# A change to a kernel

A Trainium2 kernel in raw Bass. Each change is traced through the code before it is run; then its result is given, and at the end why.

## The inputs

From the reference program:

~~~python
kernel_name = 'mk_prb_d1_jaxref_r8_9fe5c6'
~~~

The reference program's inputs, by name, type and shape:

~~~text
L0_attn_x: float32 [32, 256, 128]
L0_attn_Wq: float32 [128, 128]
L0_attn_bq: float32 [128]
L0_attn_Wk: float32 [128, 128]
L0_attn_bk: float32 [128]
L0_attn_Wv: float32 [128, 128]
L0_attn_bv: float32 [128]
L0_attn_Wo: float32 [128, 128]
L0_attn_bo: float32 [128]
L0_attn_Wt: float32 [128, 1]
L0_attn_bt: float32 [1]
L0_attn_Wg: float32 [128, 128]
L0_attn_bg: float32 [128]
L0_ffn_weight: float32 [128, 128]
~~~

## The kernel

This version passes the check below. Parts that the changes do not touch are left out, as marked.

~~~python
from contextlib import ExitStack
import concourse.bass as bass
from concourse import mybir
P = 128
F32 = mybir.dt.float32
BF16 = mybir.dt.bfloat16
F16 = mybir.dt.float16
I32 = mybir.dt.int32
ALU = mybir.AluOpType
ACT = mybir.ActivationFunctionType
AX = mybir.AxisListType
B, S, D = 32, 256, 128
H, DH = 16, 8
KEEP = S // 4
T = S // P
HH = H // 2
PARTS = 3
STACK = PARTS * PARTS * DH
ROWS = STACK + PARTS
VW = PARTS * DH + 1
EPS_LN = 1e-5
NORM_FLOOR = 1e-12
Q_SCALE = 0.25
# ... lines 24 to 29 left out
RING_V = 7
# ... lines 31 to 33 left out
ROOT_BITS = float(0x5F3759DF)
CREDIT = 1
DMA_CREDIT = 16
N_STACK_DMA = 2 * PARTS * PARTS
OFFSET = {"ln": 2, "front": 1, "c0": 0, "c1": -1, "c2": -2, "c3": -3, "f": -4, "back": -5}
SETS = 5
FIRST, LAST = -2, B + 4
STEADY = (5, B - 2)
STEPS = 8
SLOT = {"c0": 0, "c3": 1, "c1": 2, "t": 0, "f": 0, "c2": 1, "v": 2, "x": 2}
TURN = (7, 3)
def static(i):
    return isinstance(i, int)
def on(stage, i):
    return not static(i) or 0 <= i + OFFSET[stage] < B
def prev(i):
    return i - 1 if static(i) else i
def sets_on(i, g):
# ... lines 52 to 64 stand in the diff
        self.sem, self.per, self.unit, self.credit = sem, per, unit, credit
    def at(self, i, k):
        if static(i):
            n = sum(self.per(j) for j in range(FIRST, i)) + k
            return n * self.unit + self.credit
        base = sum(self.per(j) for j in range(FIRST, STEADY[0]))
        full = self.per(STEADY[0])
        return i * (full * self.unit) + ((base - STEADY[0] * full + k) * self.unit + self.credit)
def build(nc, x, Wq, bq, Wk, bk, Wv, bv, Wo, bo, Wt, bt, Wg, bg, Wf, same_head, head_pick, out):
    ctx = ExitStack()
    with ctx:
# ... lines 76 to 81 left out
        ident = sb("ident", [P, P])
# ... lines 83 to 86 left out
        w_ffn = sb("w_ffn", [P, D])
        w_o = sb("w_o", [P, D])
        wt_col = sb("wt_col", [P, 1])
        wt_wide = sb("wt_wide", [P, P])
# ... lines 91 to 95 left out
        neg_half = sb("neg_half", [P, 4 * H])
# ... lines 97 to 99 left out
        one_bf = sb("one_bf", [P, 1], BF16)
# ... lines 101 to 105 left out
        mv = sb("mv", [P, T, 2])
        var_eps = sb("var_eps", [P, T])
        rstd0 = sb("rstd0", [P, T])
        rstd_t = sb("rstd_t", [P, T])
        rstd = sb("rstd", [P, T])
        xn = sb("xn", [P, T, D])
        xnT = sb("xnT", [P, S])
        xsum = sb("xsum", [P, 1])
        qkvg = sb("qkvg", [P, T, 4 * D])
        sq = sb("sq", [P, T, 2 * D])
        norm2 = sb("norm2", [P, T * 2 * H])
        inv0 = sb("inv0", [P, T * 2 * H])
        inv_t = sb("inv_t", [P, T * 2 * H])
        inv = sb("inv", [P, T * 2 * H])
        qkn = sb("qkn", [P, T, 2 * D])
        kn_bf = sb("kn_bf", [P, T, D], BF16)
        rest = sb("rest", [P, 2 * S])
        parts = sb("parts", [P, PARTS, 2 * S], BF16)
        v_rest = sb("v_rest", [P, T, D])
        gate_e = sb("gate_e", [P, T, D])
# ... lines 126 to 138 left out
        v_parts = sb("v_parts", [P, RING_V, T, H, VW], BF16)
        base_r = sb("base_r", [P, RING_V, T, D])
        gate_r = sb("gate_r", [P, RING_V, T, D])
# ... lines 142 to 177 left out
        thrT = [sb(f"thrT{f}", [SETS * PARTS * HH, S], BF16) for f in range(2)]
# ... lines 179 to 190 left out
        attn = sb("attn", [P, T, D])
        attnT = sb("attnT", [P, S])
        mix = sb("mix", [P, T, D])
        res = sb("res", [P, T, D])
        slot = [psum(f"slot{k}", 2) for k in range(3)]
# ... lines 196 to 198 left out
        s_const, s_ident, s_pset, s_setup, s_wfT, s_wsign = (sem(n) for n in ("s_const", "s_ident", "s_pset", "s_setup", "s_wfT", "s_wsign"))
        front = lambda n=1: (lambda i: n * on("front", i))
        ln = lambda n=1: (lambda i: n * on("ln", i))
        back = lambda n=1: (lambda i: n * on("back", i))
# ... lines 203 to 205 left out
        def csig(name, per, unit=1, credit=0):
            return Count(sem(name), per, unit, credit)
        full = [csig(f"s_full{k}", njobs(k)) for k in range(3)]
# ... lines 209 to 222 left out
        s_rden = csig("s_rden", lambda i: on("f", prev(i)) + on("f", i))
        s_attn = csig("s_attn", lambda i: on("f", prev(i)) + on("f", i))
        s_attn_saved = csig("s_attn_saved", back(), 16, DMA_CREDIT)
        half_on = lambda i: any(on(c, i) for c in ("c0", "c1", "c2", "c3"))
# ... lines 227 to 236 stand in the diff
        s_xsum = csig("s_xsum", front())
        s_qkvg = csig("s_qkvg", front(2))
        s_sq = csig("s_sq", front())
        s_gexp = csig("s_gexp", front())
        s_base = csig("s_base", front())
        s_tz = csig("s_tz", front())
# ... lines 243 to 245 left out
        s_part0 = csig("s_part0", front(2))
        s_rest = csig("s_rest", front(2))
        s_part1 = csig("s_part1", front())
        s_vp1 = csig("s_vp1", front())
        s_vparts = csig("s_vparts", front())
        s_parts = csig("s_parts", front())
        s_stack = csig("s_stack", front(N_STACK_DMA), 16, DMA_CREDIT)
        s_gram = csig("s_gram", front(2))
# ... lines 254 to 260 stand in the diff
        s_out = csig("s_out", back(), 16, DMA_CREDIT)
        s_dchain = sem("s_dchain")
        s_pchain = sem("s_pchain")
        flag_head = mask_a[0][0:1].rearrange("p a t s -> p (a t s)").bitcast(I32)[:, 0:B * H]
# ... lines 265 to 280 left out
        def wait(eng, c, i, k):
            value = c.at(i, k)
            if not static(value) or value > 0:
                eng.wait_ge(c.sem, value)
# ... lines 285 to 291 left out
        def wait_full(eng, i, g, job):
            wait(eng, full[SLOT[job]], i, slot_index(i, g, job) + 1)
        def readers(name, i, g):
# ... lines 295 to 298 left out
            if name == "f":
                return [(s_probs, g + 1)]
            if name == "v":
# ... lines 302 to 310 stand in the diff
                ii = i - back_by if static(i) else i
                for gg in range(STEPS):
                    for j in jobs(ii, gg):
                        if back_by == 0 and (gg, j) == (g, job):
                            break
                        if SLOT[j] == SLOT[job]:
                            before.append((gg, j))
                    else:
                        continue
                    break
                if before:
                    gg, j = before[-1]
                    for c, k in readers(j, ii, gg):
                        if static(i):
                            wait(eng, c, ii, k)
                        else:
                            wait(eng, c, i, k - back_by * c.per(STEADY[0]))
                    return
                if static(i) and ii <= FIRST:
                    return
# ... lines 331 to 344 left out
            def wait(self, but=0):
                if self.n > but:
                    self.eng.wait_ge(self.sem, self.n - but)
            def add(self, ins):
                self.n += 1
                ins.then_inc(self.sem, 1)
# ... lines 351 to 368 left out
                            end()
                    finish(b)
                    end()
# ... lines 372 to 378 stand in the diff
            for n, v in enumerate((bq, bk, bv, bg)):
                sp.dma_start(bias_all[:, n * D:(n + 1) * D],
                             v.rearrange("(a d) -> a d", a=1).broadcast_to([P, D])).then_inc(s_const, 16)
# ... lines 382 to 390 left out
            def rows(i, g):
                f = TURN.index(g)
# ... lines 393 to 408 stand in the diff
                    sp.dma_start(x_in[:, :, :], x_v[i + 2]).then_inc(s_x.sem, 16)
                if on("front", i):
                    r = ring(sp, i, 1, RING_S)
                    for a in range(PARTS):
                        for b in range(PARTS):
                            r0 = (a * PARTS + b) * DH
                            for dst, part, c0 in ((q_stack, a, 0), (k_stack, b, S)):
                                if (a, b, c0) == (0, 0, 0):
                                    wait(sp, s_parts, i, 1)
                                sp.dma_start(dst[r0:r0 + DH, bass.ds(r * (H * S), H * S)].rearrange("d (h s) -> d h s", h=H),
                                             parts[:, part, c0:c0 + S]).then_inc(s_stack.sem, 16)
# ... lines 420 to 431 left out
                sp.wait_ge(x_sems["parts"], 1)
# ... lines 433 to 448 left out
        def _(pe):
            for c in s_counted:
                pe.sem_inc(c.sem, CREDIT)
            pe.wait_ge(s_const, 16 * N_CONST)
# ... lines 453 to 458 stand in the diff
                    if on(st, i):
                        rq[st] = ring(pe, i, OFFSET[st], RING_S)
                def operand(stack, st, h, c, n, rows=ROWS):
                    return stack[0:rows, bass.ds(rq[st] * (H * S) + (h * S + c), n)]
                def scores(st, g):
                    if not on(st, i):
                        return
                    if g in (0, 4):
                        if st == "c0":
# ... lines 468 to 474 stand in the diff
                            h = 2 * g + hh
                            mm = pe.matmul(slot[SLOT[st]][:, hh * 512 + kt * S:hh * 512 + (kt + 1) * S],
                                           operand(k_stack, st, h, kt * P, P), operand(q_stack, st, h, 0, S), start=True, stop=True)
                    mm.then_inc(full[SLOT[st]].sem, 1)
                def count(mask, col, j, g):
                    s = g % 4
                    for hh in range(2):
                        for qt in range(T):
                            c = (j * T + qt) * HH + 2 * s + hh
                            for kt in range(T):
                                mm = pe.matmul(p_cnt[:, c:c + 1], mask[:, hh, kt, qt * P:(qt + 1) * P], col, start=(kt == 0), stop=(kt == T - 1))
# ... lines 486 to 491 left out
                def select(g, hh):
# ... lines 493 to 500 left out
                    for qt in range(T):
                        pe.matmul(p_sel[:, qt * S:(qt + 1) * S], operand(q_stack, "c3", h, qt * P, P, STACK),
                                  operand(k_stack, "c3", h, 0, S, STACK), start=True, stop=False, skip_group_check=True)
                        for kt in range(T):
                            mm = pe.matmul(p_sel[:, qt * S + kt * P:qt * S + (kt + 1) * P], m[:, hh, kt, qt * P:(qt + 1) * P],
                                           neg_ident[:, :], start=False, stop=True, skip_group_check=True)
                    mm.then_inc(s_sel.sem, 1)
                def values(g):
# ... lines 509 to 512 left out
                    wait(pe, s_plo, i, g + (1 if on("f", prev(i)) else 0) if g else 1)
                    wait_free(pe, i, g, "v")
                    for hh in range(2):
                        for qt in range(T):
                            n = 0
                            for pr in (p_hi, p_lo):
                                for kt in range(T):
                                    mm = pe.matmul(slot[SLOT["v"]][:, (hh * T + qt) * VW:(hh * T + qt + 1) * VW],
                                                   pr[gp % 2][:, hh, kt, qt * P:(qt + 1) * P],
                                                   v_parts[:, bass.ds(rv, 1), kt, 2 * gp + hh, :], start=(n == 0), stop=(n == 3))
                                    n += 1
                    mm.then_inc(full[SLOT["v"]].sem, 1)
                def extra(g):
# ... lines 526 to 554 stand in the diff
                        for c in range(2):
                            for t in range(T):
                                pe.transpose(px[:, (c * T + t) * P:(c * T + t + 1) * P], qkn[:, t, c * D:(c + 1) * D], ident[:, :])
                        for t in range(T):
# ... lines 559 to 571 stand in the diff
                            mm = pe.matmul(px[:, t * P:(t + 1) * P], attnT[:, t * P:(t + 1) * P], w_o[:, :], start=True, stop=True)
                    mm.then_inc(full[SLOT["x"]].sem, 1)
                def turn(g):
                    if "t" not in jobs(i, g):
                        return
                    wait(pe, s_thr, i, 1 + (1 if g == TURN[0] and sets_on(i, TURN[1]) else 0))
                    wait_free(pe, i, g, "t")
                    pt = slot[SLOT["t"]][:, :].bitcast(BF16)
                    n = SETS * PARTS * HH
                    for qt in range(T):
                        mm = pe.transpose(pt[0:n, qt * P:(qt + 1) * P], thr_parts[:, qt, :, :, :].rearrange("p s c h -> p (s c h)"), ident_bf[:, :])
# ... lines 583 to 604 stand in the diff
            pe.matmul(p_cnt[0:1, :], ones_col[:, :], bad_all[:, :, :].rearrange("p b h -> p (b h)"), start=True,
                      stop=True).then_inc(x_sems["flags"], 1)
            section_end(pe, "pe")
            def prepare(b):
                pe.wait_ge(x_sems["xn"], 1)
                for t in range(T):
                    mm = pe.transpose(x_tr[:, t * P:(t + 1) * P], xn[:, t, :], ident[:, :])
                mm.then_inc(x_sems["xT"], 1)
                pe.wait_ge(x_sems["xnT"], 1)
                for t in range(T):
                    pe.matmul(x_proj[t], xnT[:, t * P:(t + 1) * P], w_all[:, :], start=True, stop=True).then_inc(x_sems["proj"], 1)
                pe.wait_ge(x_sems["xsum"], 1)
                pe.matmul(p_cnt[:, 32:33], wt_wide[:, :], xsum[:, :], start=True, stop=True).then_inc(x_sems["z"], 1)
                pe.wait_ge(x_sems["qkn"], 2)
                for c in range(2):
                    for t in range(T):
                        mm = pe.transpose(x_tr[:, (c * T + t) * P:(c * T + t + 1) * P], qkn[:, t, c * D:(c + 1) * D], ident[:, :])
                mm.then_inc(x_sems["qkT"], 1)
            def head(h):
# ... lines 624 to 626 left out
                for t in range(T):
                    pe.wait_ge(x_sems["probs"], t + 1)
                    for j in range(T):
                        mm = pe.transpose(x_prT[t][:, j * P:(j + 1) * P], probs[:, 1, t, j * P:(j + 1) * P], ident[:, :])
# ... lines 631 to 634 left out
                        pe.wait_ge(x_sems["attn"], t)
# ... lines 636 to 654 left out
        def _(act):
# ... lines 656 to 658 left out
            def body(i):
                fr, bk = on("front", i), on("back", i)
                rf = ring(act, i, -4, RING_V) if on("f", i) else None
                r_next = ring(act, i, 1, RING_V) if fr else None
                def sign(j, g):
                    if not on(C[j], i):
                        return
                    wait(act, s_counted[j], i, g)
                    wait_full(act, i, g, C[j])
                    act.activation(mask_a[j][:, :, :, :].rearrange("p a t s -> p (a t s)"), slot[SLOT[C[j]]][:, :],
                                   ACT.Sign).then_inc(s_mask[j].sem, 1)
                def copy_counts(g):
# ... lines 671 to 679 left out
                    act.copy(cnt[g // 4][:, lo:hi, :, :].rearrange("p c t h -> p (c t h)"),
                             p_cnt[:, lo * T * HH:hi * T * HH]).then_inc(s_cnt.sem, 1)
# ... lines 682 to 739 stand in the diff
            def prepare(b):
                act.wait_ge(x_sems["xT"], 1)
                act.copy(xnT[:, :], x_tr[:, 0:S]).then_inc(x_sems["xnT"], 1)
                act.wait_ge(x_sems["qkvg"], 2)
                act.activation(gate_e[:, :, :], qkvg[:, :, 3 * D:4 * D], ACT.Exp, scale=-1.0).then_inc(x_sems["gexp"], 1)
                act.wait_ge(x_sems["tz"], 1)
                act.activation(temp_w[:, 1:2], temp_w[:, 0:1], ACT.Exp, scale=-1.0).then_inc(x_sems["texp"], 1)
                act.wait_ge(x_sems["qkT"], 1)
                act.mul(rest[:, 0:S], x_tr[:, 0:S], Q_SCALE).then_inc(x_sems["rest"], 1)
                act.copy(rest[:, S:2 * S], x_tr[:, S:2 * S]).then_inc(x_sems["rest"], 1)
# ... lines 750 to 761 left out
        def _(dve):
# ... lines 763 to 766 left out
            dve.wait_ge(s_pset, 1)
# ... lines 768 to 772 left out
            dve.tensor_copy(wt_wide[:, :], wt_col[:, 0:1].broadcast_to([P, P])).then_inc(s_setup, 1)
            def body(i):
                fr, bk = on("front", i), on("back", i)
                chain = Chain(dve, s_dchain)
                r_next = ring(dve, i, 1, RING_V) if fr else None
                r_back = ring(dve, i, -5, RING_V) if bk else None
# ... lines 779 to 839 stand in the diff
                                          inv[:, t * 2 * H:(t + 1) * 2 * H].rearrange("p (c h a) -> p c h a", c=2, a=1).broadcast_to([P, 2, H, DH]),
                                          ALU.mult).then_inc(s_qkn.sem, 1)
# ... lines 842 to 853 left out
                    if (g, pos) == (4, 3):
                        chain.wait()
                        dve.reciprocal(escale_r[:, bass.ds(r_next, 1)], temp_w[:, 4:5]).then_inc(s_escale.sem, 1)
# ... lines 857 to 880 stand in the diff
                    if (g, pos) == (6, 1):
                        wait(dve, s_mom, i, 2)
                        chain.add(dve.tensor_reduce(mom2[:, :, :], prod.rearrange("p t (d h) -> p t h d", d=DH), AX.X, ALU.add))
# ... lines 884 to 899 left out
                    if (g, pos) == (6, 4):
                        chain.wait()
                        chain.add(dve.tensor_tensor(dev[:], devz[:], var[:], ALU.mult))
                        wait(dve, s_thr, i, 1 if sets_on(i, TURN[1]) else 0)
                        chain.wait()
# ... lines 905 to 925 stand in the diff
                        chain.wait()
                        for t in range(T):
                            ins = dve.tensor_scalar(xn[:, t, :], x_in[:, t, :], mv[:, t, 0:1], rstd[:, t:t + 1], ALU.subtract, ALU.mult)
# ... lines 929 to 935 stand in the diff
                        wait(dve, s_ytaken, i, 1)
                        chain.add(dve.tensor_tensor(mix[:, :, :], mix[:, :, :], at(gate_r, r_back), ALU.mult))
                    if (g, pos) == (7, 3):
                        chain.wait()
                        wait(dve, s_out, i, 0)
                        dve.tensor_tensor(res[:, :, :], mix[:, :, :], at(base_r, r_back), ALU.add).then_inc(s_res.sem, 1)
                def piece(g, pos):
                    if fr:
                        front_piece(g, pos)
                    if on("ln", i):
                        norm_piece(g, pos)
                    if bk:
                        back_piece(g, pos)
# ... lines 949 to 955 left out
                for g in range(STEPS):
# ... lines 957 to 959 left out
                        dve.tensor_scalar(mask_d[g % 2][:, :, :, :].rearrange("p a t s -> p (a t s)"), slot[SLOT["c3"]][:, :], 0.0, None,
                                          ALU.is_ge).then_inc(s_dmask.sem, 1)
# ... lines 962 to 967 left out
                    if on("f", i if g else prev(i)):
# ... lines 969 to 972 left out
                        elif g == 0 and (not static(i) or "v" in jobs(i - 1, 7)):
                            wait(dve, full[SLOT["v"]], i, 0)
# ... lines 975 to 978 left out
                    if on("f", i):
                        wait(dve, s_plo, i, g + on("f", prev(i)))
# ... lines 981 to 984 left out
                    piece(g, 3)
                    if on("c3", i):
# ... lines 987 to 993 stand in the diff
                            wait(dve, s_attn, i, 0)
                        if g == 5:
                            wait(dve, s_attn, i, on("f", prev(i)))
                        wait_full(dve, i, g, "v")
                        hp = 2 * (gp % 4)
                        dve.tensor_copy(av[gp // 4][:, :, hp:hp + 2, :].rearrange("p q h v -> p h q v"),
                                        slot[SLOT["v"]][:, 0:2 * T * VW].rearrange("p (h q v) -> p h q v", h=2, q=T)).then_inc(s_av.sem, 1)
# ... lines 1001 to 1006 stand in the diff
            section_end(dve, "dve")
            dve.wait_ge(x_sems["flags"], 1)
# ... lines 1009 to 1030 left out
                dve.wait_ge(x_sems["rstd0"], 1)
# ... lines 1032 to 1041 left out
                dve.wait_ge(x_sems["xnT"], 1)
                dve.tensor_reduce(xsum[:, :], xnT[:, :], AX.X, ALU.add).then_inc(x_sems["xsum"], 1)
                for t in range(T):
                    dve.wait_ge(x_sems["proj"], t + 1)
                    dve.tensor_tensor(qkvg[:, t, :], x_proj[t], bias_all[:, :], ALU.add).then_inc(x_sems["qkvg"], 1)
                dve.wait_ge(x_sems["z"], 1)
                dve.tensor_scalar(temp_w[:, 0:1], p_cnt[:, 32:33], 1.0 / S, bias_t[:, 0:1], ALU.mult, ALU.add).then_inc(x_sems["tz"], 1)
                dve.wait_ge(x_sems["sq"], 1)
                link(dve.tensor_reduce(norm2[:, :], sq[:, :, :].rearrange("p t (c d) -> p (t c) d", d=DH), AX.X, ALU.add))
                dve.tensor_scalar(norm2[:, :], norm2[:, :], NORM_FLOOR ** 2, None, ALU.max).then_inc(x_sems["norm2"], 1)
# ... lines 1052 to 1057 left out
                dve.wait_ge(x_sems["norm2"], 1)
# ... lines 1059 to 1062 left out
                dve.wait_ge(x_sems["qkvg"], 2)
# ... lines 1064 to 1096 left out
                                      ALU.mult).then_inc(x_sems["attn"], 1)
# ... lines 1098 to 1107 left out
        def _(pool):
# ... lines 1109 to 1127 left out
            def body(i):
# ... lines 1129 to 1140 left out
                def normalise(f, ii, k):
                    if not on("f", ii):
                        return
                    wait(pool, s_rden, i, k)
                    if f == 0:
                        wait(pool, s_attn_saved, i, 1 if on("back", i) else 0)
                        wait(pool, s_aTc, i, 1 if on("back", i) else 0)
                    a = av[f]
                    tt(av_s[:], a[:, :, :, 0:DH], a[:, :, :, DH:2 * DH], ALU.add)
                    tt(av_t[:], av_s[:], a[:, :, :, 2 * DH:3 * DH], ALU.add)
                    chain.wait()
                    pool.tensor_tensor(attn[:, :, f * HH * DH:(f + 1) * HH * DH].rearrange("p t (h d) -> p t h d", h=HH), av_t[:],
                                       rden[f][:, :, :].rearrange("p t (h a) -> p t h a", a=1).broadcast_to([P, T, HH, DH]),
                                       ALU.mult).then_inc(s_attn.sem, 1)
# ... lines 1155 to 1253 left out
                if sets_on(i, TURN[1]):
                    wait(pool, s_thrT, i, 0)
# ... lines 1256 to 1258 left out
                if on("front", i):
                    r = ring(pool, i, 1, RING_V)
                    vp = lambda k: v_parts[:, bass.ds(r, 1), :, :, k * DH:(k + 1) * DH].rearrange("p r t h d -> p (r t) h d")
                    vr = v_rest[:, :, :].rearrange("p t (h d) -> p t h d", h=H)
                    wait(pool, s_vp1, i, 1)
                    tt(vr, qkvg[:, :, 2 * D:3 * D].rearrange("p t (h d) -> p t h d", h=H), vp(0), ALU.subtract)
# ... lines 1265 to 1281 stand in the diff
                pool.drain()
                pool.wait_ge(s_done, len(s_go))
                pool.sem_clear(s_done)
# ... lines 1285 to 1290 left out
            def prepare(b):
                pool.wait_ge(x_sems["var"], 1)
                pool.tensor_tensor(rstd0[:, :], var_eps[:, :], neg_half[:, 0:T], ALU.pow).then_inc(x_sems["rstd0"], 1)
                pool.wait_ge(x_sems["qkvg"], 2)
                pool.tensor_tensor(sq[:, :, :], qkvg[:, :, 0:2 * D], qkvg[:, :, 0:2 * D], ALU.mult).then_inc(x_sems["sq"], 1)
                pool.wait_ge(x_sems["norm2"], 1)
                pool.tensor_tensor(inv0[:, :], norm2[:, :], neg_half[:, :], ALU.pow).then_inc(x_sems["inv0"], 1)
                pool.wait_ge(x_sems["rest"], 2)
# ... lines 1299 to 1303 left out
                pool.tensor_copy(parts[:, PARTS - 1, :], rest[:, :]).then_inc(x_sems["parts"], 1)
# ... lines 1305 to 1311 left out
def kernel(**inputs):
# ... lines 1313 to 1318 left out
    for name in _INS:
        a = _np.ascontiguousarray(inputs[name])
        arrays[f"in_{name}"] = a
        args.append(nc.dram_tensor(f"in_{name}", a.shape, _mybir.dt.from_np(a.dtype), kind="ExternalInput").ap())
# ... lines 1323 to 1325 left out
    for name, a in shapes.items():
        arrays[name] = a
        args.append(nc.dram_tensor(name, a.shape, _mybir.dt.float32, kind="ExternalInput").ap())
    args.append(nc.dram_tensor("out_0", (B, S, D), _mybir.dt.float32, kind="ExternalOutput").ap())
# ... lines 1330 to 1332 left out
~~~

## The check

Each version is built for the chip and then run in the instruction-level simulator with its race detector on. The run must end, and the outputs must be finite and agree with the reference within bounds. A version can fail by a data race, a semaphore race, a deadlock, NaN or inf, wrong values, a read of memory that it has not written, or a refusal by the build. The simulator fills memory that was never written with NaN and refuses most reads of bytes that still belong to an earlier tile.

## Change 1, to the kernel above

~~~diff
--- before.py
+++ after.py
@@ -52,13 +52,14 @@
     first = 1 if g == TURN[0] else 0
     return [s for s in range(SETS) if not static(i) or 0 <= i + first - s < B]
 def jobs(i, g):
-    out = [name for name in ("c0", "c3", "c1", "f", "c2") if on(name, i)]
+    out = [name for name in ("c0", "c3") if on(name, i)]
+    if (g in (1, 2, 3, 5, 6) and on("front", i)) or (g in (4, 7) and on("back", i)):
+        out.append("x")
+    if g in TURN and sets_on(i, g):
+        out.append("t")
+    out += [name for name in ("f", "c1", "c2") if on(name, i)]
     if on("f", i if g else prev(i)):
         out.append("v")
-    if g in TURN and sets_on(i, g):
-        out.append("t")
-    if (g in (0, 1, 2, 4, 5) and on("front", i)) or (g in (2, 6) and on("back", i)):
-        out.append("x")
     return out
 class Count:
     def __init__(self, sem, per, unit=1, credit=0):
@@ -227,10 +228,9 @@
         s_cnt = csig("s_cnt", lambda i: 2 * half_on(i), credit=CREDIT)
         s_thr = csig("s_thr", turns)
         s_thrT = csig("s_thrT", turns)
-        s_rows = [csig(f"s_rows{f}", (lambda g: lambda i: len(sets_on(i, g)))(TURN[f]), 16, DMA_CREDIT) for f in range(2)]
+        s_rows = [[csig(f"s_rows{f}_{k}", (lambda g, k: lambda i: k in sets_on(i, g))(TURN[f], k), 16, DMA_CREDIT) for k in range(SETS)]
+                  for f in range(2)]
         s_x = csig("s_x", ln(), 16)
-        s_var = csig("s_var", ln())
-        s_rstd0 = csig("s_rstd0", ln())
         s_xn = csig("s_xn", ln())
         s_shift = csig("s_shift", front())
         s_xnT = csig("s_xnT", front())
@@ -254,7 +254,7 @@
         s_mom = csig("s_mom", front(2))
         s_t0 = csig("s_t0", front(2))
         s_escale = csig("s_escale", front())
-        s_gate = csig("s_gate", front())
+        s_gate = csig("s_gate", front(2))
         s_aTc = csig("s_aTc", back())
         s_ytaken = csig("s_ytaken", back())
         s_res = csig("s_res", back(), credit=CREDIT)
@@ -302,9 +302,8 @@
                 return [(s_av, g + on("f", prev(i)))]
             if name == "t":
                 return [(s_thrT, 1 + (1 if g == TURN[0] and sets_on(i, TURN[1]) else 0))]
-            fr, bk = on("front", i), on("back", i)
-            return {0: [(s_xnT, 1)], 1: [(s_qkvg, 2)], 2: [(s_tz, 1)] * fr + [(s_aTc, 1)] * bk,
-                    4: [(s_part0, 2), (s_rest, 2), (s_gram, 2)], 5: [(s_mom, 2)], 6: [(s_ytaken, 1)]}[g]
+            return {1: [(s_xnT, 1)], 2: [(s_qkvg, 2)], 3: [(s_base, 1), (s_tz, 1)], 4: [(s_aTc, 1)],
+                    5: [(s_part0, 2), (s_rest, 2), (s_gram, 2)], 6: [(s_mom, 2)], 7: [(s_ytaken, 1)]}[g]
         def wait_free(eng, i, g, job):
             before = []
             for back_by in range(0, 4):
@@ -372,7 +371,7 @@
         block = ctx.enter_context(nc.Block())
         @block.sync
         def _(sp):
-            for c in (s_out, s_stack, s_attn_saved, s_rows[0], s_rows[1]):
+            for c in (s_out, s_stack, s_attn_saved, *s_rows[0], *s_rows[1]):
                 sp.sem_inc(c.sem, DMA_CREDIT)
             for n, w in enumerate((Wq, Wk, Wv, Wg)):
                 sp.dma_start(w_all[:, n * D:(n + 1) * D], w).then_inc(s_const, 16)
@@ -393,16 +392,18 @@
                 active = sets_on(i, g)
                 if not active:
                     return
-                for s in active:
+                for s in (0, 3, 4, 1, 2):
+                    if s not in active:
+                        continue
                     r = ring(sp, i, (1 if g == TURN[0] else 0) - s, RING_S)
                     wait(sp, s_thrT, i, 1 + (1 if g == TURN[0] and sets_on(i, TURN[1]) else 0))
                     sp.dma_start(q_stack[STACK:ROWS, bass.ds(r * (H * S) + f * HH * S, HH * S)].rearrange("r (h s) -> r h s", h=HH),
-                                 thrT[f][s * PARTS * HH:(s + 1) * PARTS * HH, :]).then_inc(s_rows[f].sem, 16)
+                                 thrT[f][s * PARTS * HH:(s + 1) * PARTS * HH, :]).then_inc(s_rows[f][s].sem, 16)
             def body(i):
+                rows(i, 3)
                 if on("back", i):
                     wait(sp, s_attn, i, 1)
                     sp.dma_start(attn_dram[i - 5], attn[:, :, :].rearrange("p t d -> p (t d)")).then_inc(s_attn_saved.sem, 16)
-                rows(i, 3)
                 if on("ln", i):
                     if on("front", i):
                         wait(sp, s_base, i, 1)
@@ -453,6 +454,7 @@
             pe.wait_ge(s_ident, 1)
             pe.transpose(slot[0][:, 0:P], w_ffn_raw[:, :], ident[:, :]).then_inc(s_wfT, 1)
             pe.wait_ge(s_setup, 2)
+            pe.wait_ge(s_pset, 3)
             def body(i):
                 rq = {}
                 for st in ("c0", "c1", "c2", "c3", "f"):
@@ -468,7 +470,8 @@
                             if g == 0:
                                 wait(pe, s_stack, i, 0)
                         f = g // 4
-                        wait(pe, s_rows[f], i, 0 if f == 0 else len(sets_on(i, TURN[1])))
+                        k = ("c0", "c1", "c2", "c3", "f").index(st)
+                        wait(pe, s_rows[f][k], i, 0 if f == 0 else int(k in sets_on(i, TURN[1])))
                     wait_free(pe, i, g, st)
                     for hh in range(2):
                         for kt in range(T):
@@ -526,29 +529,28 @@
                     if "x" not in jobs(i, g):
                         return
                     px = slot[SLOT["x"]]
-                    fr, bk = on("front", i), on("back", i)
-                    if g == 0:
+                    if g == 1:
                         wait(pe, s_xn, i, 0)
                         wait_free(pe, i, g, "x")
                         for t in range(T):
                             mm = pe.transpose(px[:, t * P:(t + 1) * P], xn[:, t, :], ident[:, :])
-                    if g == 1:
+                    if g == 2:
                         wait(pe, s_xnT, i, 1)
                         wait_free(pe, i, g, "x")
                         for t in range(T):
                             mm = pe.matmul(px[:, t * 512:(t + 1) * 512], xnT[:, t * P:(t + 1) * P], w_all[:, :], start=True, stop=True)
-                    if g == 2:
+                    if g == 3:
+                        wait(pe, s_xsum, i, 1)
                         wait_free(pe, i, g, "x")
-                        if fr:
-                            wait(pe, s_xsum, i, 1)
-                            for t in range(T):
-                                mm = pe.matmul(px[:, t * P:(t + 1) * P], xnT[:, t * P:(t + 1) * P], w_ffn[:, :], start=True, stop=True)
-                            mm = pe.matmul(px[:, S:S + 1], wt_wide[:, :], xsum[:, :], start=True, stop=True)
-                        if bk:
-                            wait(pe, s_attn, i, 1)
-                            for t in range(T):
-                                mm = pe.transpose(px[:, 512 + t * P:512 + (t + 1) * P], attn[:, t, :], ident[:, :])
+                        for t in range(T):
+                            mm = pe.matmul(px[:, t * P:(t + 1) * P], xnT[:, t * P:(t + 1) * P], w_ffn[:, :], start=True, stop=True)
+                        mm = pe.matmul(px[:, S:S + 1], wt_wide[:, :], xsum[:, :], start=True, stop=True)
                     if g == 4:
+                        wait(pe, s_attn, i, 1)
+                        wait_free(pe, i, g, "x")
+                        for t in range(T):
+                            mm = pe.transpose(px[:, t * P:(t + 1) * P], attn[:, t, :], ident[:, :])
+                    if g == 5:
                         wait(pe, s_qkn, i, 2)
                         wait(pe, s_knbf, i, 1)
                         wait_free(pe, i, g, "x")
@@ -559,13 +561,13 @@
                             pe.matmul(px[:, 512:512 + P], kn_bf[:, t, :], kn_bf[:, t, :], start=(t == 0), stop=(t == T - 1))
                         for t in range(T):
                             mm = pe.matmul(px[:, 512 + P:512 + P + 1], kn_bf[:, t, :], one_bf[:, :], start=(t == 0), stop=(t == T - 1))
-                    if g == 5:
+                    if g == 6:
                         wait(pe, s_gram, i, 2)
                         wait(pe, s_part0, i, 2)
                         wait_free(pe, i, g, "x")
                         for t in range(T):
                             mm = pe.matmul(px[:, t * S:t * S + P + H], parts[:, 0, t * P:(t + 1) * P], gram[:, :], start=True, stop=True)
-                    if g == 6:
+                    if g == 7:
                         wait(pe, s_aTc, i, 1)
                         wait_free(pe, i, g, "x")
                         for t in range(T):
@@ -583,22 +585,22 @@
                     mm.then_inc(full[SLOT["t"]].sem, 1)
                 for g in range(STEPS):
                     scores("c0", g)
+                    scores("c3", g)
+                    extra(g)
+                    if g in (0, 4) and half_on(i):
+                        wait(pe, s_cnt, i, g // 4)
                     if g % 4:
                         count_sign(2, g - 1)
-                    scores("c3", g)
-                    scores("c1", g)
-                    if g in (0, 4) and half_on(i):
-                        wait(pe, s_cnt, i, g // 4)
                     count_sign(0, g)
+                    turn(g)
                     scores("f", g)
                     select(g, 0)
+                    scores("c1", g)
                     scores("c2", g)
                     count_sign(1, g)
                     values(g)
                     if g % 4 == 3:
                         count_sign(2, g)
-                    turn(g)
-                    extra(g)
                     select(g, 1)
             run(pe, body)
             section_end(pe, "pe")
@@ -682,58 +684,55 @@
                 if rf is not None:
                     act.copy(scale_now[:, :], escale_r[:, bass.ds(rf, 1)]).then_inc(s_scale.sem, 1)
                     wait(act, s_scale, i, 1)
+                px = slot[SLOT["x"]]
                 for g in range(STEPS):
                     sign(0, g)
-                    if g == 2 and fr:
-                        wait(act, s_qkvg, i, 2)
-                        act.activation(sq[:, :, :], qkvg[:, :, 0:2 * D], ACT.Square).then_inc(s_sq.sem, 1)
-                    sign(1, g)
+                    if "t" in jobs(i, g):
+                        f = TURN.index(g)
+                        wait_full(act, i, g, "t")
+                        n = SETS * PARTS * HH
+                        act.copy(thrT[f][:, :], slot[SLOT["t"]][:, :].bitcast(BF16)[0:n, 0:S]).then_inc(s_thrT.sem, 1)
+                    if g == 1 and fr:
+                        wait_full(act, i, g, "x")
+                        act.copy(xnT[:, :], px[:, 0:S]).then_inc(s_xnT.sem, 1)
+                    if g == 4 and bk:
+                        wait_full(act, i, g, "x")
+                        act.copy(attnT[:, :], px[:, 0:S]).then_inc(s_aTc.sem, 1)
+                    if g == 5 and fr:
+                        wait(act, s_stack, i, 0)
+                        wait_full(act, i, g, "x")
+                        act.mul(parts[:, 0, 0:S], px[:, 0:S], Q_SCALE).then_inc(s_part0.sem, 1)
+                        act.copy(parts[:, 0, S:2 * S], px[:, S:2 * S]).then_inc(s_part0.sem, 1)
                     if on("f", i):
                         wait(act, s_probs, i, g)
                         wait_full(act, i, g, "f")
                         act.activation(expd[:, :, :, :].rearrange("p a t s -> p (a t s)"), slot[SLOT["f"]][:, :], ACT.Exp,
                                        scale=scale_now[:, 0:1]).then_inc(s_exp.sem, 1)
+                    if g == 5 and fr:
+                        wait(act, s_rest, i, 2)
+                        act.copy(parts[:, 1, :], rest[:, :]).then_inc(s_part1.sem, 1)
+                    sign(1, g)
+                    if g == 2 and fr:
+                        wait(act, s_qkvg, i, 2)
+                        act.activation(sq[:, :, :], qkvg[:, :, 0:2 * D], ACT.Square).then_inc(s_sq.sem, 1)
                     sign(2, g)
                     copy_counts(g)
-                    if "t" in jobs(i, g):
-                        f = TURN.index(g)
-                        wait(act, s_rows[f], i, 0)
-                        wait_full(act, i, g, "t")
-                        n = SETS * PARTS * HH
-                        act.copy(thrT[f][:, :], slot[SLOT["t"]][:, :].bitcast(BF16)[0:n, 0:S]).then_inc(s_thrT.sem, 1)
                     if on("f", i):
                         if g:
                             if "v" in jobs(i, g - 1):
                                 wait_full(act, i, g - 1, "v")
                         elif not static(i) or "v" in jobs(i - 1, 7):
-                            full_v = full[SLOT["v"]]
-                            wait(act, full_v, i, 0)
+                            wait(act, full[SLOT["v"]], i, 0)
                         wait(act, s_probs, i, g + 1)
                         act.copy(p_hi[g % 2][:, :, :, :].rearrange("p a t s -> p (a t s)"),
                                  probs[:, :, :, :].rearrange("p a t s -> p (a t s)")).then_inc(s_phi.sem, 1)
-                    px = slot[SLOT["x"]]
-                    if g == 0 and fr:
-                        wait_full(act, i, g, "x")
-                        act.copy(xnT[:, :], px[:, 0:S]).then_inc(s_xnT.sem, 1)
-                    if g == 2:
-                        if fr:
-                            act.copy(v_parts[:, bass.ds(r_next, 1), :, :, 0:DH].rearrange("p r t h d -> p (r t) h d"),
-                                     qkvg[:, :, 2 * D:3 * D].rearrange("p t (h d) -> p t h d", h=H)).then_inc(s_vp1.sem, 1)
-                            act.activation(gate_e[:, :, :], qkvg[:, :, 3 * D:4 * D], ACT.Exp, scale=-1.0).then_inc(s_gexp.sem, 1)
-                        if bk:
-                            wait_full(act, i, g, "x")
-                            act.copy(attnT[:, :], px[:, 512:512 + S]).then_inc(s_aTc.sem, 1)
+                    if g == 2 and fr:
+                        act.copy(v_parts[:, bass.ds(r_next, 1), :, :, 0:DH].rearrange("p r t h d -> p (r t) h d"),
+                                 qkvg[:, :, 2 * D:3 * D].rearrange("p t (h d) -> p t h d", h=H)).then_inc(s_vp1.sem, 1)
+                        act.activation(gate_e[:, :, :], qkvg[:, :, 3 * D:4 * D], ACT.Exp, scale=-1.0).then_inc(s_gexp.sem, 1)
                     if g == 3 and fr:
                         wait(act, s_tz, i, 1)
                         act.activation(temp_w[:, 1:2], temp_w[:, 0:1], ACT.Exp, scale=-1.0).then_inc(s_texp.sem, 1)
-                    if g == 4 and fr:
-                        wait(act, s_stack, i, 0)
-                        wait_full(act, i, g, "x")
-                        act.mul(parts[:, 0, 0:S], px[:, 0:S], Q_SCALE).then_inc(s_part0.sem, 1)
-                        act.copy(parts[:, 0, S:2 * S], px[:, S:2 * S]).then_inc(s_part0.sem, 1)
-                    if g == 5 and fr:
-                        wait(act, s_rest, i, 2)
-                        act.copy(parts[:, 1, :], rest[:, :]).then_inc(s_part1.sem, 1)
             run(act, body)
             section_end(act, "act")
             section_end(act, "act")
@@ -779,61 +778,45 @@
                 px = slot[SLOT["x"]]
                 def at(r_buf, r):
                     return r_buf[:, bass.ds(r, 1), :, :].rearrange("p r t d -> p (r t) d")
-                def newton(start, half_t, power, done):
-                    chain.wait()
-                    chain.add(dve.tensor_tensor(half_t, start, start, ALU.mult))
-                    yield
-                    chain.wait()
-                    chain.add(dve.tensor_tensor(half_t, half_t, power, ALU.mult))
-                    yield
-                    chain.wait()
-                    chain.add(dve.tensor_scalar(half_t, half_t, -0.5, 1.5, ALU.mult, ALU.add))
-                    yield
-                    chain.wait()
-                    chain.add(dve.tensor_tensor(done, half_t, start, ALU.mult))
-                    yield
-                def root_step(k):
+                def root_step(value, root, work, k):
                     chain.wait()
                     if k == 0:
-                        chain.add(dve.tensor_scalar(inv[:, :].bitcast(I32), norm2[:, :].bitcast(I32), -0.5, ROOT_BITS, ALU.mult, ALU.add))
+                        chain.add(dve.tensor_scalar(root[:, :].bitcast(I32), value[:, :].bitcast(I32), -0.5, ROOT_BITS, ALU.mult, ALU.add))
                     elif k % 3 == 1:
-                        chain.add(dve.tensor_tensor(inv_t[:, :], inv[:, :], inv[:, :], ALU.mult))
+                        chain.add(dve.tensor_tensor(work[:, :], root[:, :], root[:, :], ALU.mult))
                     elif k % 3 == 2:
-                        chain.add(dve.scalar_tensor_tensor(out=inv_t[:, :], in0=inv_t[:, :], scalar=-0.5, in1=norm2[:, :],
+                        chain.add(dve.scalar_tensor_tensor(out=work[:, :], in0=work[:, :], scalar=-0.5, in1=value[:, :],
                                                            op0=ALU.mult, op1=ALU.mult))
                     else:
-                        chain.add(dve.scalar_tensor_tensor(out=inv[:, :], in0=inv_t[:, :], scalar=1.5, in1=inv[:, :],
+                        chain.add(dve.scalar_tensor_tensor(out=root[:, :], in0=work[:, :], scalar=1.5, in1=root[:, :],
                                                            op0=ALU.add, op1=ALU.mult))
-                rstd_steps = newton(rstd0[:, :], rstd_t[:, :], var_eps[:, :], rstd[:, :])
                 def front_piece(g, pos):
                     if (g, pos) == (0, 3):
                         wait(dve, s_xn, i, 0)
                         dve.tensor_tensor(at(shift_r, r_next), bias_o[:, :, :], xn[:, :, :], ALU.subtract).then_inc(s_shift.sem, 1)
-                    if (g, pos) == (1, 1):
+                    if (g, pos) == (1, 3):
                         wait(dve, s_xnT, i, 1)
                         dve.tensor_reduce(xsum[:, :], xnT[:, :], AX.X, ALU.add).then_inc(s_xsum.sem, 1)
-                    if (g, pos) == (1, 5):
-                        wait_full(dve, i, 1, "x")
+                    if (g, pos) == (2, 0):
+                        wait_full(dve, i, 2, "x")
                         for t in range(T):
                             dve.tensor_tensor(qkvg[:, t, :], px[:, t * 512:(t + 1) * 512], bias_all[:, :], ALU.add).then_inc(s_qkvg.sem, 1)
-                    if (g, pos) == (2, 2):
+                    if (g, pos) == (2, 4):
                         wait(dve, s_sq, i, 1)
                         chain.add(dve.tensor_reduce(norm2[:, :], sq[:, :, :].rearrange("p t (c d) -> p (t c) d", d=DH), AX.X, ALU.add))
-                    if (g, pos) == (2, 3):
+                    if (g, pos) == (2, 5):
                         chain.wait()
                         chain.add(dve.tensor_scalar(norm2[:, :], norm2[:, :], NORM_FLOOR ** 2, None, ALU.max))
-                    if (g, pos) == (2, 5):
-                        wait_full(dve, i, 2, "x")
+                    if (g, pos) == (3, 0):
+                        wait_full(dve, i, 3, "x")
                         dve.tensor_tensor(at(base_r, r_next), px[:, 0:S].rearrange("p (t d) -> p t d", t=T), x_in[:, :, :],
                                           ALU.add).then_inc(s_base.sem, 1)
                         dve.tensor_scalar(temp_w[:, 0:1], px[:, S:S + 1], 1.0 / S, bias_t[:, 0:1], ALU.mult, ALU.add).then_inc(s_tz.sem, 1)
-                    if g == 2 and pos > 3:
-                        root_step(pos - 4)
-                    if g == 3 and pos < 4:
-                        root_step(2 + 2 * pos)
-                        root_step(3 + 2 * pos)
-                    if g == 3 and pos in (4, 5):
-                        t = pos - 4
+                    if g == 3 and pos >= 1:
+                        root_step(norm2, inv, inv_t, 2 * pos - 2)
+                        root_step(norm2, inv, inv_t, 2 * pos - 1)
+                    if g == 4 and pos in (0, 1):
+                        t = pos
                         chain.wait()
                         dve.tensor_tensor(qkn[:, t, :].rearrange("p (c d h) -> p c h d", c=2, d=DH),
                                           qkvg[:, t, 0:2 * D].rearrange("p (c h d) -> p c h d", c=2, d=DH),
@@ -857,24 +840,24 @@
                     if (g, pos) == (4, 2):
                         wait(dve, s_gexp, i, 1)
                         chain.add(dve.tensor_scalar(gate_e[:, :, :], gate_e[:, :, :], 1.0, None, ALU.add))
-                    if (g, pos) == (4, 4):
-                        chain.wait()
-                        dve.reciprocal(at(gate_r, r_next), gate_e[:, :, :]).then_inc(s_gate.sem, 1)
-                    if (g, pos) == (4, 5):
-                        wait_full(dve, i, 4, "x")
+                    if (g, pos) in ((4, 5), (5, 5)):
+                        chain.wait()
+                        dve.reciprocal(at(gate_r, r_next)[:, g - 4, :], gate_e[:, g - 4, :]).then_inc(s_gate.sem, 1)
+                    if (g, pos) == (5, 0):
+                        wait_full(dve, i, 5, "x")
                         dve.tensor_tensor(gram[:, 0:P], px[:, 512:512 + P], mask_same[:, :], ALU.mult).then_inc(s_gram.sem, 1)
                         dve.tensor_scalar(gram[:, P:P + H], mask_pick[:, :], px[:, 512 + P:512 + P + 1], None, ALU.mult).then_inc(s_gram.sem, 1)
-                    if (g, pos) == (5, 0):
+                    if (g, pos) == (5, 1):
                         wait(dve, s_part0, i, 2)
                         for c, scale in ((0, Q_SCALE), (1, 1.0)):
                             dve.scalar_tensor_tensor(out=rest[:, c * S:(c + 1) * S], in0=px[:, c * S:(c + 1) * S], scalar=scale,
                                                      in1=parts[:, 0, c * S:(c + 1) * S], op0=ALU.mult, op1=ALU.subtract).then_inc(s_rest.sem, 1)
-                    if (g, pos) == (6, 0):
+                    if (g, pos) == (5, 4):
                         wait(dve, s_part1, i, 1)
                         wait(dve, s_rest, i, 2)
                         dve.tensor_tensor(parts[:, 2, :], rest[:, :], parts[:, 1, :], ALU.subtract).then_inc(s_parts.sem, 1)
                     if (g, pos) == (6, 0):
-                        wait_full(dve, i, 5, "x")
+                        wait_full(dve, i, 6, "x")
                         y = px[:, 0:2 * S].rearrange("p (t c) -> p t c", t=T)
                         dve.tensor_tensor(prod, y[:, :, 0:D], qkn[:, :, 0:D], ALU.mult).then_inc(s_mom.sem, 1)
                         dve.tensor_scalar(mean[:, :, :], y[:, :, D:D + H], 1.0 / S, None, ALU.mult).then_inc(s_mom.sem, 1)
@@ -905,21 +888,19 @@
                         dve.scalar_tensor_tensor(out=t0_next[:], in0=dev[:], scalar=Z0, in1=mean[:], op0=ALU.mult, op1=ALU.add).then_inc(s_t0.sem, 1)
                         dve.tensor_scalar(step_next[:], dev[:], KAPPA, None, ALU.mult).then_inc(s_t0.sem, 1)
                 def norm_piece(g, pos):
-                    if g == 4 and pos in (0, 1):
+                    if g == 5 and pos in (0, 1):
                         if pos == 0:
                             wait(dve, s_x, i, 1)
                         chain.add(dve.bn_stats(bn[:, pos, :], x_in[:, pos, :]))
-                    if g == 4 and pos in (2, 3):
+                    if g == 5 and pos in (2, 3):
                         chain.wait()
                         chain.add(dve.bn_aggr(mv[:, pos - 2, :], bn[:, pos - 2, :]))
-                    if (g, pos) == (4, 4):
-                        chain.wait()
-                        dve.tensor_scalar(var_eps[:, :], mv[:, :, 1], EPS_LN, None, ALU.add).then_inc(s_var.sem, 1)
-                    if g == 6 and 1 <= pos <= 4:
-                        if pos == 1:
-                            wait(dve, s_var, i, 1)
-                            wait(dve, s_rstd0, i, 1)
-                        next(rstd_steps)
+                    if (g, pos) == (5, 4):
+                        chain.wait()
+                        chain.add(dve.tensor_scalar(var_eps[:, :], mv[:, :, 1], EPS_LN, None, ALU.add))
+                    if g == 6 and pos >= 1:
+                        root_step(var_eps, rstd, rstd_t, 2 * pos - 2)
+                        root_step(var_eps, rstd, rstd_t, 2 * pos - 1)
                     if (g, pos) == (7, 5):
                         if fr:
                             wait(dve, s_xnT, i, 1)
@@ -929,7 +910,7 @@
                         ins.then_inc(s_xn.sem, 1)
                 def back_piece(g, pos):
                     if (g, pos) == (7, 0):
-                        wait_full(dve, i, 6, "x")
+                        wait_full(dve, i, 7, "x")
                         dve.tensor_tensor(mix[:, :, :], px[:, 0:S].rearrange("p (t d) -> p t d", t=T), at(shift_r, r_back),
                                           ALU.add).then_inc(s_ytaken.sem, 1)
                     if (g, pos) == (7, 1):
@@ -987,7 +968,6 @@
                         if g in (0, 4):
                             wait(dve, s_thr, i, 0 if g == 0 else (1 if sets_on(i, TURN[1]) else 0))
                         largest(i, g, 0, 2 * g + 1)
-                    piece(g, 4)
                     if "v" in jobs(i, g):
                         gp = (g - 1) % STEPS
                         if g == 1:
@@ -1001,6 +981,7 @@
                         if g in (0, 4):
                             wait(dve, s_av, i, g + on("f", prev(i)))
                             dve.reciprocal(rden[gp // 4][:, :, :], av[gp // 4][:, :, :, VW - 1]).then_inc(s_rden.sem, 1)
+                    piece(g, 4)
                     piece(g, 5)
                 chain.end()
             run(dve, body)
@@ -1265,17 +1246,13 @@
                     tt(vp(1), vr, ones_col[:, 0:1].rearrange("p (a b c) -> p a b c", a=1, b=1).broadcast_to([P, T, H, DH]), ALU.mult)
                     chain.wait()
                     pool.tensor_tensor(vp(2), vr, vp(1), ALU.subtract).then_inc(s_vparts.sem, 1)
-                if on("ln", i):
-                    wait(pool, s_var, i, 1)
-                    chain.wait()
-                    pool.tensor_tensor(rstd0[:, :], var_eps[:, :], neg_half[:, 0:T], ALU.pow).then_inc(s_rstd0.sem, 1)
-                normalise(0, i, on("f", prev(i)) + 1)
                 if sets_on(i, TURN[0]):
                     wait(pool, s_thrT, i, 1 if sets_on(i, TURN[1]) else 0)
                 turn(TURN[0])
                 if on("front", i):
                     wait(pool, s_t0, i, 2)
                 send(TURN[0])
+                normalise(0, i, on("f", prev(i)) + 1)
                 chain.end()
             run(pool, body)
             def end():
~~~

### Trace

**Step 1. The hunks.**
- `jobs`: slot order becomes c0, c3, x, t, f, c1, c2, v. The x jobs move to steps 1, 2, 3, 5, 6 (front) and 4, 7 (back).
- `s_rows`: one semaphore per half becomes one per half and set. `s_var` and `s_rstd0` go.
- `s_gate` becomes `front(2)`.
- `readers` for x are re-keyed.
- SP: the row credits go to ten semaphores, the set order is 0,3,4,1,2, and `rows(i, 3)` precedes the attn store.
- PE: adds `pe.wait_ge(s_pset, 3)`, per-set waits and new `extra` steps, and changes the issue order.
- ACT: new order. The `s_rows` wait before the `thrT` copy is gone.
- DVE: `root_step` is generalised and serves rstd too. Pieces move, and piece 4 comes after the `av` copy.
- Pool: the rstd0 pow is removed. `normalise(0)` runs after `send(TURN[0])`.

**Step 2. Does PE order match `jobs`?** PE issues c0, c3, extra, turn, f, select, c1, c2, values. Slot 0 gets c0, t, f; slot 1 gets c3, c2; slot 2 gets x, c1, v. `jobs` lists the same sequences. `wait_free` takes `before[-1]` from that list, so it names the true predecessor.

**Step 3. Are the x readers complete?**
- x1 is read by ACT `xnT` (`s_xnT` 1).
- x2 is read by DVE qkvg (2).
- x3 is read by base and z (`s_base`, `s_tz`).
- x4 is read by `attnT` (`s_aTc`).
- x5 is read by part0 2, rest 2 and gram 2.
- x6 is read by prod and mean (`s_mom` 2).
- x7 is read by mix (`s_ytaken`).

Each entry of the dict agrees. In the epilogue at i=36, f is off and v(0) exists through `prev`. There x4 follows v(0), and x7 follows x4 with reader `s_aTc`.

**Step 4. PSUM banks.** In x5, ACT reads columns 0:512 (bank 0) while DVE at (5,0) reads 512 to 640 (bank 1). DVE touches bank 0 only at (5,1), behind `wait(dve, s_part0, i, 2)`. x4 and x3 each have one reading engine. x6 writes 144 columns at 0 and at 256, all in bank 0, and DVE alone reads them. No two engines meet.

**Step 5. Is `thrT[f]` overwritten while its DMAs read it?** The direct wait `wait(act, s_rows[f], i, 0)` is gone. For f=0, `rows(i-1, 7)` sends sets s with 0 <= i-s < 32. PE at g=0 of step i waits on `s_rows[0][k]` for each stage on at i. Offsets 0 to -4 give the same condition. All five waits precede `turn(7)`, and ACT copies only after `wait_full(act, i, g, "t")`.

For f=1, the sets of `rows(i, 3)` are awaited at g=4 of step i with `int(k in sets_on(i, TURN[1]))`. The next `turn(3)` comes in step i+1. The order holds through PE.

**Step 6. `s_rows[f][k]` values.** The credit is 16, and each on-step adds 16. At i=0, set 0 waits for 16 + 16·1 (sent at i=-1). Only one DMA per semaphore is in flight, because the next needs `s_thrT`, which follows the PE wait. This is tighter than five DMAs sharing one count, which the Trainium skill's page on DMA warns about. In the steady loop `full` is True, so the arithmetic gives 16 per step.

**Step 7. Does the earlier `turn` let rows land under a reader?** `rows(i, 7)` writes heads 0..7. PE at g=7 still has f, c1 and c2 to issue with h=14,15. `rows(i, 3)` writes heads 8..15 while PE at g=3 reads h=6,7. `select` reads only rows 0:STACK. The ranges are disjoint.

**Step 8. Deadlock at g=1 and g=2.** PE x1 needs av(0) from DVE at g=0. ACT does sign0(1), then xnT. c1(1) waits for `s_xnT`. DVE (1,3) takes xsum. PE x2 then needs av(1). DVE (2,0) waits for x2, and c1(2) waits for qkvg. DVE in front of (2,0) needs at most c3(2), f(2) or select(2,0), all before c1(2). ACT exp(2) precedes sign(1,2). sq follows sign1, and DVE (2,4) waits for it after the v copy, which itself needs sign1. No cycle.

**Step 9. g=3.** `turn(3)` needs `s_thr` 1 from Pool's first turn, built from the last step's counts. f(3) waits for `s_thrT`; ACT does the t copy before exp. The base piece at (3,0) releases c1(3).

**Step 10. g=5.** ACT does part0, exp, part1, sign1. part1 needs rest from DVE (5,1), which needs only part0 and possibly exp or select, all issued before c1(5). (5,4) waits for part1 after av. PE x6 needs gram and part0. It closes.

**Step 11. g=7.** `turn(7)` now stands before f(7). It needs Pool's second `s_thr`, which may need `s_t0` 2. Those increments stand with the (6,4) block, before any DVE work at g=7. That block waits for `s_thr` 1 only. No loop.

**Step 12. Pool's `normalise(0)` late.** It waits for `s_rden`, `s_attn_saved` and `s_aTc`, all available by g=4. DVE waits for it at g=1 of the next step, `wait(dve, s_attn, i, 0)`. PE x4 and SP wait only for count 1, which is `normalise(1)`. The next `normalise(1)` follows on Pool, after the saved and aTc waits.

**Step 13. `root_step`.** k=2·pos-2 and 2·pos-1 for pos 1..5 gives 0..9, ending with a root update. Each call begins with `chain.wait()`, as a same-engine read after write needs per the Trainium skill's VectorE page. norm2 is ready at (2,5) and inv is read at (4,0) after a chain wait. `var_eps` is now a chain add at (5,4), and rstd finishes at (6,5), before (7,5). Three Newton passes from the bit estimate reach about fp32 rounding. All operands are SBUF tiles of equal shape.

**Step 14. Gate.** `gate_e` gets +1 at (4,2). The halves are inverted at (4,5) and (5,5), each after `chain.wait()`. The slices are `[P, D]` on both sides. ACT rewrites `gate_e` only in the next step, after `s_qkvg`, which DVE raises later than both. `gate_r` is read at ring -5 in later steps.

**Step 15. Lost transitive edges.** The pow chain once ordered Pool's setup before PE through `s_xn`. The new `pe.wait_ge(s_pset, 3)` restores an edge. The increments of `s_pset` are left out, so whether it reaches 3 is not visible.

**Step 16. `kn_bf`.** Its producer and piece positions (lines 842 to 853 or Pool) are left out. `qkn` half 1 moved from (3,5) to (4,1). A DVE copy at (4,0) waiting for `s_qkn` 2 would hang, but no printed line shows one.

**Step 17. Counts.** `p_cnt` is rewritten only after `wait(pe, s_cnt, i, g // 4)`, which precedes the counts at g=0 and 4. `count_sign(2, g-1)` runs only for g%4 != 0 and before c2(g), so ACT's sign2(g) is served.

**Step 18. Weighing.** No printed line leads to a failure. The riskiest access is ACT's `thrT[f]` write without its own DMA wait, closed by `wait(pe, s_rows[f][k], ...)` ahead of `turn`. What remains is unseen: the `s_pset` total and the `kn_bf` position, either of which would show as a hang. The forecast is a pass.

Verdict before the run: it passes the check (chance of passing: 83 in 100).

### Result

The version passed the check.

## Why change 1 passed

A near version failed with a data race:

~~~text
RaceCondition: Single-core race (core 0)
READ(one_bf) without proper synchronization with prior op WRITE(one_bf) which is Pool instruction #14, but this READ is only synchronized with Pool instructions through #7.
Prior Instruction I-13213 :  PL Memset out=[dt.bfloat16@one_bf_set:[[1, 128], [1, 1]]] mode=Const constant=16256 
Current Instruction I-764 :  PE Matmult out=[dt.float32@slot2_set+640:[[1024, 128], [1, 1]]] in=[dt.bfloat16@one_bf_set:[[1, 128], [1, 1]], dt.bfloat16@kn_bf_set:[[256, 128], [1, 128]]] start_tensor_calc=True stop_tensor_calc=False tile_size=(128, 128) tile_position=(0, 0) 
~~~

From that version to this one:

~~~diff
--- before.py
+++ after.py
@@ -455,4 +455,5 @@
             pe.transpose(slot[0][:, 0:P], w_ffn_raw[:, :], ident[:, :]).then_inc(s_wfT, 1)
             pe.wait_ge(s_setup, 2)
+            pe.wait_ge(s_pset, 3)
             def body(i):
                 rq = {}
~~~

The place most easily broken is the start-up order between Pool's constants and PE. The change deletes Pool's `pow` into `rstd0`, along with DVE's `wait(dve, s_rstd0, i, 1)` and the `s_rstd0` increment. `rstd` then fed `xn`, and PE waited for `s_xn`. As that `pow` followed Pool's setup, those waits also carried the setup memsets to PE before its first matmul on `one_bf`. After the change `rstd` comes from `root_step` on DVE alone, so `s_xn` no longer carries Pool's later setup; DVE's printed `dve.wait_ge(s_pset, 1)` covers only an early part of it.

The near version lacked only `pe.wait_ge(s_pset, 3)`. Its message names the pair: I-13213, a Pool memset of `one_bf` and Pool instruction #14, against I-764, the PE matmul reading `one_bf` into `slot2` at column 640, which is `512 + P`. PE was ordered with Pool only through #7. The rule, from the message, is that a read needs a synchronization chain from the write. The Bass code must supply that chain between engines. The added wait supplies it. The increments of `s_pset` are left out; that the third covers #14 is inferred from the pass.

The dropped `s_rows` wait before the `thrT` copy is also covered: PE meets each due `wait(pe, s_rows[f][k], ...)` before `turn`, and ACT copies only after `wait_full(act, i, g, "t")`.

On a chip. No chip run of this version is shown, and a pass in the simulator leaves that open.

The trace in hindsight. The forecast was right. Step 15 decided it: "The pow chain once ordered Pool's setup before PE through `s_xn`". It named the lost order and the new wait, but not `one_bf`, and step 18 ranked the `thrT` copy as riskier. Recounted: 2·5 row semaphores, 16 + 16·1 = 32 at i=0, k from 0 to 9, and 256 + 144 = 400 columns within one bank of 512. Steps 11, 15 and 16 rested partly on left-out lines: the place of Pool's `s_thr` increments, the `s_pset` total and the `kn_bf` position. The `s_t0` increments are printed: the diff's line 905 follows directly on line 904 of the (6,4) block. The pass settles that none of them hangs in the simulator."}

To carry over. When a change moves work off an engine and deletes its semaphore, list what else that engine had written earlier, such as setup constants, and check that every reader on another engine still has a chain of waits back to those writes.
